# A change to a kernel

A Trainium2 kernel in raw Bass. Each change is traced through the code before it is run; then its result is given, and at the end why.

## The inputs

From the reference program:

~~~python
kernel_name = 'mk_decoder_preln_d1_seqx_r8_6490e1'
~~~

The reference program's inputs, by name, type and shape:

~~~text
x: float32 [16, 128, 256]
ctx_512: float32 [16, 128, 64]
L0_attn_Wr: float32 [256, 256]
L0_attn_br: float32 [256]
L0_attn_Wk: float32 [256, 256]
L0_attn_bk: float32 [256]
L0_attn_Wv: float32 [256, 256]
L0_attn_bv: float32 [256]
L0_attn_Wg: float32 [256, 256]
L0_attn_bg: float32 [256]
L0_attn_Wo: float32 [256, 256]
L0_attn_bo: float32 [256]
L0_attn_ln_g: float32 [256]
L0_attn_ln_b: float32 [256]
L0_attn_maa_k: float32 [256]
L0_attn_maa_v: float32 [256]
L0_attn_maa_r: float32 [256]
L0_attn_maa_g: float32 [256]
L0_attn_time_decay: float32 [32]
L0_attn_time_faaaa: float32 [32]
L0_xattn_Wq: float32 [256, 256]
L0_xattn_Wkv_expand: float32 [512, 64]
L0_xattn_Wout: float32 [256, 256]
L0_ffn_router_w: float32 [8, 256]
L0_ffn_w_gate: float32 [8, 256, 176]
L0_ffn_w_up: float32 [8, 256, 176]
L0_ffn_w_down: float32 [8, 176, 256]
L0_ffn_sw_gate: float32 [256, 704]
L0_ffn_sw_up: float32 [256, 704]
L0_ffn_sw_down: float32 [704, 256]
L0_ffn_shared_gate_w: float32 [256]
~~~

## The kernel

This version passes the check below. Parts that the changes do not touch are left out, as marked.

~~~python
from contextlib import ExitStack
import concourse.bass as bass
from concourse import mybir
F32 = mybir.dt.float32
F32R = mybir.dt.float32r
BF16 = mybir.dt.bfloat16
I32 = mybir.dt.int32
ALU = mybir.AluOpType
ACT = mybir.ActivationFunctionType
AX = mybir.AxisListType.X
P = 128
NEG = -1.0e30
def decoder_layer(nc, x, ctx_in, Wr, br, Wk, bk, Wv, bv, Wg, bg, Wo, bo, ln_g, ln_b,
                  maa_k, maa_v, maa_r, maa_g, time_decay, time_faaaa, Wq, Wkv, Wout,
                  router_w, w_gate, w_up, w_down, sw_gate, sw_up, sw_down, shared_gate_w, out):
    B, T, C = x.shape
    H = time_decay.shape[0]
    N = C // H
    L = ctx_in.shape[2]
    XH = 16
    XD = C // XH
    E, _, I = w_gate.shape
    SI = sw_gate.shape[1]
    KC = C // P
    GB = 4
    NG = B // GB
    GT = GB * T
    HT = GT // 2
    NR = E * I
    NF = NR + SI
    FB = -(-NF // P)
    FP = FB * P
    FN = 2 * FB
    TICKS = FN + 4
    LN_EPS = 1e-5
    GN_EPS = 1e-5 * 64
    assert T == P and KC == 2 and GT == 512 and N == 8 and XD == 16 and NF - (FB - 1) * P == 64
    es = ExitStack()
    with es:
        def sb(name, shape, dt):
            return es.enter_context(nc.sbuf_tensor(name, shape, dt))
        def sb_with_view(name, view, shape):
            at = -(-nc.sbuf_base // 32) * 32
            t = sb(name, shape, F32R)
            return t, nc.alloc_sbuf_tensor_at(view, shape, F32, offset=at)
        def sem(name):
            return es.enter_context(nc.semaphore(name))
        ident = sb("ident", [P, P], F32)
# ... lines 49 to 68 left out
        BR, BK, BG, LNG, LNB, MR, MK, MV, MG = range(9)
# ... lines 70 to 79 left out
        CWS = 3
# ... lines 81 to 89 left out
        A = sb("A", [P, 10240], F32)
# ... lines 91 to 93 left out
        XX = A[:, 2048:3072].rearrange("p (k b t) -> p k b t", k=KC, b=GB)
        vt = tokx
        gact = A[:, 3072:4096].rearrange("p (k n) -> p k n", k=KC)
        VW = 4 * N
# ... lines 98 to 102 left out
        cwT = A[0:E + 1, R2 + 3080:R2 + 3080 + GT]
# ... lines 104 to 106 left out
        QT = GT // 2
        ysb = rT
        def y_part_of(e):
            return A[:, e * QT:(e + 1) * QT]
# ... lines 111 to 120 left out
        S = sb("S", [P, 400], F32)
        taken = [0]
        def small(n, w):
            taken[0] += n * w
            return S[:, taken[0] - n * w:taken[0]].rearrange("p (n w) -> p n w", n=n)
# ... lines 126 to 129 left out
        cw = small(GB, E + 1)
# ... lines 131 to 139 left out
        cwD = nc.dram_tensor("cw_rows", (NG, E + 1, GT), F32, kind="Internal").ap()
        PSB = es.enter_context(nc.psum_tensor("bank", [P, 8, 512], F32))
        PS = [PSB[:, i, :] for i in range(8)]
# ... lines 143 to 180 left out
        xm_ready = sem("xm_ready")
# ... lines 182 to 232 left out
        cw_turned = sem("cw_turned")
        cwT_ready = sem("cwT_ready")
        cw_out = sem("cw_out")
        cwb_in = [sem(f"cwb_in{s}") for s in range(CWS)]
# ... lines 237 to 245 left out
        R_EXP = 14
        R_STEPS = 20
        GN_STEPS = 12
        CONSTS = 2 + 1 + 3 + 1 + 3 * GB + 2 + 2 + E + 1 + 3 + 3
        block = es.enter_context(nc.Block())
        sq = [Wr, Wk, Wv, Wg, None, Wo, Wq, Wout, None]
        W_V, W_KV, W_RT = 2, 4, 8
# ... lines 253 to 257 left out
        W_BANK = [0, 1, 5, 6, 7, 0, 1, 5, 6]
        W_EARLY = 4
        def taken_by_act(n):
            return n + 1 if n < W_V else n
        wd = w_down.rearrange("e i h -> (e i) h")
        RB = NR // P
        SB = SI // P
        FW = [(wGh, wGl, rawG, 0), (wGh, wGl, rawG, 1), (wUh, wUl, rawU, 0), (wUh, wUl, rawU, 1)]
        FD = [(0, 6), (6, RB), (RB, RB + SB)]
        NFW = len(FW) + len(FD) + 1
        def split_part(n, pool_side):
            if n < 4:
                hi, lo, raw, k = FW[n]
                w = slice(FCUT, NF) if pool_side else slice(0, FCUT)
                return hi[:, k, w], lo[:, k, w], raw[:, k, w]
            if n < 7:
                j0, j1 = FD[n - 4]
                cut = j0 + 2 * (j1 - j0) // 3
                w = slice(cut, j1) if pool_side else slice(j0, cut)
                return wDh[:, w, :], wDl[:, w, :], rawD[:, w, :]
            return wDh[0:64, FB - 1, :], wDl[0:64, FB - 1, :], rawD[0:64, FB - 1, :]
        FCUT = 2 * NF // 3
        def split_hi(n):
            if n < 4:
                hi, lo, raw, k = FW[n]
                return hi[:, k, 0:NF], raw[:, k, 0:NF]
            if n < 7:
                j0, j1 = FD[n - 4]
                return wDh[:, j0:j1, :], rawD[:, j0:j1, :]
            return wDh[0:64, FB - 1, :], rawD[0:64, FB - 1, :]
        F_LANDED = [32, 64, 96, 128, 144, 160, 176, 192]
        def expert_rows(j):
            cuts = sorted({j * P, min((j + 1) * P, NF)} | {n * I for n in range(1, E + 1) if j * P < n * I < (j + 1) * P})
            return [(a - j * P, b - j * P, min(a // I, E)) for a, b in zip(cuts, cuts[1:])]
        CW_DMAS = [len(expert_rows(n % FB)) for n in range(FN)]
        def cwb_landed(g, n):
            c = g * FN + n
            return 16 * sum(CW_DMAS[m % FN] for m in range(c % CWS, c + 1, CWS))
        POINTS = ["n0", "n1", "n2", "n3", "n4"] + [f"x{b}{p}" for b in range(GB) for p in "abc"] + ["r0"]
        COUNT = dict(n0=1, n1=2, n2=3, n3=4, n4=1, r0=3)
        for b in range(GB):
            for p in "abc":
                COUNT[f"x{b}{p}"] = 2
        LAST = dict(COUNT, x0a=1, x1a=1, x2a=1, r0=6)
        assert sum(COUNT.values()) == sum(LAST.values()) == TICKS
        def ticks_at(g, point):
            count = LAST if g == NG - 1 else COUNT
            first = sum(count[p] for p in POINTS[:POINTS.index(point)])
            return range(first, first + count[point])
        FIRST_PIECE = POINTS.index("x0a")
        def piece_at(point):
            n = POINTS.index(point) - FIRST_PIECE
            return n if 0 <= n < NFW else None
        @block.sync
        def _(sp):
# ... lines 313 to 334 left out
            for (j0, j1), src in zip(FD, (wd, wd, sw_down)):
                s0 = (j0 - (RB if j0 >= RB else 0)) * P
                sp.dma_start(rawD[:, j0:j1, :], src[s0:s0 + (j1 - j0) * P, :].rearrange("(j p) c -> p j c", p=P)).then_inc(f_in, 16)
            sp.dma_start(rawD[0:64, FB - 1, :], sw_down[SB * P:SI, :]).then_inc(f_in, 16)
            def ffn_tick(f, n):
                c = f * FN + n
                if n < FN:
                    if c >= CWS:
                        sp.wait_ge(h_scaled, c - CWS + 1)
                    for a, b, e in expert_rows(n % FB):
                        hs = slice((n // FB) * HT, (n // FB + 1) * HT)
                        sp.dma_start(cwb[a:b, c % CWS, :], cwD[f, e, hs].partition_broadcast(b - a)).then_inc(cwb_in[c % CWS], 16)
                for half, when in ((0, FB + 5), (1, TICKS - 1)):
                    if n == when:
                        sp.wait_ge(x3_ready, f * 2 + half + 1)
                        bs = slice(f * GB + 2 * half, f * GB + 2 * half + 2)
                        sp.dma_start(out[bs].rearrange("b t c -> t b c"), res[:, f % 2, 2 * half:2 * half + 2, :]).then_inc(out_done, 16)
            def point(g, name):
                if g:
                    for n in ticks_at(g, name):
                        ffn_tick(g - 1, n)
            for g in range(NG):
                sp.wait_ge(ctx_turned, g)
                sp.dma_start(cx[:], ctx_in[g * GB:(g + 1) * GB].rearrange("b t c -> t b c")).then_inc(ctx_arrived, 16)
                if g >= 2:
                    sp.wait_ge(out_done, 32 * (g - 1))
                sp.dma_start(res[:, g % 2], x[g * GB:(g + 1) * GB].rearrange("b t c -> t b c")).then_inc(xres_in, 16)
                for name in ("n0", "n1", "n2", "n3", "n4"):
                    point(g, name)
                if g + 1 < NG:
                    sp.wait_ge(vpad_ready, g * 8 + 8)
                    sp.wait_ge(y_part, g * 8 + 8)
                    sp.dma_start(tokx, x[(g + 1) * GB:(g + 2) * GB].rearrange("b t c -> t b c")).then_inc(x_in, 16)
                for b in range(GB):
                    for p in "abc":
                        point(g, f"x{b}{p}")
                point(g, "r0")
                sp.wait_ge(cwT_ready, g + 1)
                sp.dma_start(cwD[g], cwT).then_inc(cw_out, 16)
                sp.wait_ge(cw_out, 16 * (g + 1))
            for n in range(TICKS):
                ffn_tick(NG - 1, n)
            sp.wait_ge(out_done, 32 * NG)
        @block.gpsimd
        def _(pool):
            done = [0]
            def made(ins):
                done[0] += 1
                ins.then_inc(consts, 1)
                pool.wait_ge(consts, done[0])
# ... lines 385 to 397 left out
            headvar_made = done[0]
            def layer_rstd(s, g):
                i = 0 if s == 0 else 1
                pool.wait_ge(ln_mean[s], g * 4 + 4)
                pool.tensor_scalar(ve[:, i, :], mv[:, i, :, 1], LN_EPS, None, ALU.add).then_inc(ln_var[s], 1)
                pool.wait_ge(ln_var[s], g + 1)
                pool.tensor_tensor(rstd[:, i, :], ve[:, i, :], mhalf[:], ALU.pow).then_inc(ln_rstd[s], 1)
            layer_rstd(0, 0)
            def zero_edge(g):
                if g:
                    pool.wait_ge(o_part, g * 4)
                pool.memset(xnT[:, :, :, 0:1], 0.0).then_inc(edge_zero, 1)
# ... lines 410 to 415 left out
            def receptance(g, u):
                m, b = u // 4, u % 4
                if b == 0:
                    pool.wait_ge(r_ready, g * 2 + m + 1)
                if u == 0:
                    pool.wait_ge(mask_cols, 1)
                    if g:
                        pool.wait_ge(xn_turned[2], g * 4)
                if u >= 2:
                    pool.wait_ge(s_ready, g * 32 + 4 * (u - 1))
                pool.tensor_tensor(rbd[:, u % 2, :, :], rT[:, m, b * T:(b + 1) * T].unsqueeze(1).to_broadcast([P, 4, T]),
                                   mcol[:].unsqueeze(2).to_broadcast([P, 4, T]), ALU.mult).then_inc(rbd_ready, 1)
# ... lines 428 to 456 left out
            for t in (wDh, wDl):
                pool.memset(t[64:P, FB - 1, :].bitcast(F32), 0.0).then_inc(pads, 1)
            pool.wait_ge(pads, 6)
            def ffn_tick(f, n):
                if 2 <= n <= FN + 1:
                    c = f * FN + n - 2
                    pool.wait_ge(h_hi, c + 1)
                    pool.tensor_tensor(hT[:, c % 2, 1, :], hb[:, c % 2, :], hT[:, c % 2, 0, :].bitcast(F32),
                                       ALU.subtract).then_inc(h_lo, 1)
                if 1 <= n <= FN:
                    c = f * FN + n - 1
                    pool.wait_ge(gu_used, c + 1)
                    pool.wait_ge(cwb_in[c % CWS], cwb_landed(f, n - 1))
                    pool.tensor_tensor(hb[:, c % 2, :], hb[:, c % 2, :], cwb[:, c % CWS, :], ALU.mult).then_inc(h_scaled, 1)
            def point(g, name):
                if g:
                    for n in ticks_at(g, name):
                        ffn_tick(g - 1, n)
                elif piece_at(name) is not None and piece_at(name) < NFW - 1:
                    n = piece_at(name)
                    pool.wait_ge(f_hi, n + 1)
                    hi, lo, raw = split_part(n, True)
                    pool.tensor_tensor(lo, raw, hi.bitcast(F32), ALU.subtract).then_inc(f_lo[1], 1)
            for g in range(NG):
# ... lines 481 to 488 left out
                pool.tensor_tensor(res[:, g % 2], res[:, g % 2], boB[:].unsqueeze(1).to_broadcast([P, GB, C]), ALU.add).then_inc(xbo_ready, 1)
                point(g, "n1")
                point(g, "n2")
                layer_rstd(1, g)
                point(g, "n3")
                point(g, "n4")
                for b in range(GB):
                    point(g, f"x{b}a")
                    point(g, f"x{b}b")
                    if b == 1 and g + 1 < NG:
                        layer_rstd(0, g + 1)
                    for i in range(4):
                        pool.wait_ge(p_exp, g * 16 + 4 * b + i + 1)
                        e3 = pex[:, i, :].rearrange("p (h t) -> p h t", h=4)
                        pool.affine_select(out=e3, in_=e3, compare_op=ALU.is_ge, fill=0.0, base=0,
                                           pattern=[[0, 4], [1, T]], channel_multiplier=-1).then_inc(p_ready, 1)
                    point(g, f"x{b}c")
                point(g, "r0")
                layer_rstd(2, g)
                if g + 1 < NG:
                    zero_edge(g + 1)
                    receptance(g + 1, 0)
                    receptance(g + 1, 1)
            for n in range(TICKS):
                ffn_tick(NG - 1, n)
        @block.scalar
        def _(act):
# ... lines 516 to 520 left out
            def take_weight(n, dst):
                act.wait_ge(w_tp, n + 1)
                act.activation(dst, PS[W_BANK[n]][:, :].rearrange("p (i o) -> p i o", i=KC), ACT.Copy).then_inc(w_taken, 1)
            take_weight(0, wA[:, 0])
            take_weight(1, wA[:, 1])
            take_weight(3, wA[:, 3])
            def mixed_input(g):
                act.wait_ge(xn_turned[0], g * 4 + 4)
                act.wait_ge(edge_zero, g + 1)
                act.activation(xnT[:, 0, :, 1:T + 1], PS[2][:, :].rearrange("p (b t) -> p b t", b=GB), ACT.Copy).then_inc(xnT_act, 1)
            def take_rk(g):
                if g == 0:
                    act.wait_ge(row_in, 16 * 8)
                for m in range(2):
                    act.wait_ge(proj_done, g * 8 + m + 1)
                    act.activation(rT[:, m, :], PS[4 if m == 0 else 2][:, :], ACT.Identity, bias=cols[:, BR, m:m + 1]).then_inc(r_ready, 1)
                for m in range(2):
                    act.wait_ge(proj_done, g * 8 + 2 + m + 1)
                    act.activation(kT[:, m, :], PS[3 + m][:, :], ACT.Identity, bias=cols[:, BK, m:m + 1]).then_inc(k_ready, 1)
            def take_g(g):
                for m in range(2):
                    act.wait_ge(proj_done, g * 8 + 6 + m + 1)
                    act.activation(gact[:, m, :], PS[4 if m == 0 else 2][:, :], ACT.Silu, bias=cols[:, BG, m:m + 1]).then_inc(g_ready, 1)
            def pad_v(g, u):
                half, b = u // 4, u % 4
                if u == 0:
                    act.wait_ge(v_ready, g * 2 + 2)
                    if g == 0:
                        act.wait_ge(consts, 2 + 4 + 1)
                if u >= 2:
                    act.wait_ge(y_part, g * 8 + u - 1)
                act.activation(vpad[:, u % 2, :].rearrange("p (h n) -> p h n", n=VW)[:, :, 0:N],
                               vt[:, b, half * P:(half + 1) * P].rearrange("p (h n) -> p h n", n=N), ACT.Copy).then_inc(vpad_ready, 1)
            def take_y(g, e):
                act.wait_ge(y_part, g * 8 + 2 * (e + 1))
                if e:
                    act.wait_ge(var_done, g * 4 + e)
                act.activation(y_part_of(e), PS[4 + e % 2][:, 0:QT], ACT.Copy).then_inc(y_copied, 1)
                act.activation(y_sq, PS[4 + e % 2][:, 0:QT], ACT.Square).then_inc(y_squared, 1)
            def ffn_tick(f, n):
                if 2 <= n <= FN + 1:
                    c = f * FN + n - 2
                    act.wait_ge(h_scaled, c + 1)
                    if c >= 2:
                        act.wait_ge(down_done, c - 1)
                    act.activation(hT[:, c % 2, 0, :], hb[:, c % 2, :], ACT.Copy).then_inc(h_hi, 1)
                if 1 <= n <= FN:
                    c = f * FN + n - 1
                    act.wait_ge(gu_ready, c + 1)
                    if c >= 2:
                        act.wait_ge(h_lo, c - 1)
                    act.activation(hb[:, c % 2, :], PS[5 + c % 2][:, 0:HT], ACT.Silu).then_inc(silu_done, 1)
            def point(g, name):
                if g:
                    for n in ticks_at(g, name):
                        ffn_tick(g - 1, n)
                elif piece_at(name) is not None:
                    n = piece_at(name)
                    act.wait_ge(f_in, F_LANDED[n])
                    if n == 4:
                        act.wait_ge(w_tp, 9)
                    hi, raw = split_hi(n)
                    act.activation(hi, raw, ACT.Copy).then_inc(f_hi, 1)
            mixed_input(0)
            for n in range(2):
# ... lines 586 to 590 left out
            act.wait_ge(w_tp, W_KV + 1)
            act.activation(wK[:], PS[W_BANK[W_KV]][0:L, :], ACT.Copy).then_inc(w_taken, 1)
            take_weight(5, wO[:])
            take_weight(6, wX[:, 0])
            take_weight(7, wX[:, 1])
            act.wait_ge(w_tp, W_RT + 1)
            act.activation(wRh[:], PS[W_BANK[W_RT]][:, 0:KC * (E + 2)].rearrange("p (k e) -> p k e", k=KC), ACT.Copy).then_inc(w_taken, 1)
            for g in range(NG):
                pad_v(g, 0)
# ... lines 600 to 605 left out
                act.wait_ge(ctx_turned, g + 1)
                act.activation(cT, PS[0][0:L, :], ACT.Copy).then_inc(cT_ready, 1)
                point(g, "n0")
                for m in range(2):
# ... lines 610 to 612 left out
                    for w in range(2):
                        act.activation(kbd[:, m, w, :], PS[1 + m][:, :], ACT.Copy, scale=xcol[:, w:w + 1]).then_inc(kbd_ready, 1)
                point(g, "n1")
                point(g, "n2")
                point(g, "n3")
                act.wait_ge(xn_turned[1], g * 4 + 4)
                act.activation(xT1[:, 0, :], PS[1][:, :], ACT.Copy).then_inc(xT1_act, 1)
                point(g, "n4")
                for m in range(2):
                    act.wait_ge(qp_ready, g * 2 + m + 1)
                    act.activation(qT[:, m, :], PS[3 + m][:, :], ACT.Copy, scale=float(XD) ** -0.5).then_inc(q_ready, 1)
                for b in range(GB):
                    point(g, f"x{b}a")
                    act.wait_ge(nm_turned, g * 4 + b + 1)
                    if g == 0 and b == 0:
                        act.wait_ge(consts, CONSTS)
                    act.activation(nmT[0:2 * XH, :], PS[0].bitcast(BF16)[0:2 * XH, 0:P], ACT.Copy).then_inc(nmT_ready, 1)
                    point(g, f"x{b}b")
                    for i in range(4):
                        act.wait_ge(t_ready, g * 16 + 4 * b + i + 1)
                        if i == 0 and b:
                            act.wait_ge(o_part, g * 4 + b)
                        act.activation(pex[:, i, :], PS[i][:, :], ACT.Exp).then_inc(p_exp, 1)
                    point(g, f"x{b}c")
                point(g, "r0")
                if g + 1 < NG:
                    mixed_input(g + 1)
                act.wait_ge(xn_turned[2], g * 4 + 4)
                for k in range(2):
                    act.activation(xTf[:, 0, k, :], PS[k][:, :], ACT.Copy).then_inc(xTf_hi, 1)
                if g + 1 < NG:
                    take_rk(g + 1)
                act.wait_ge(r_step, g * R_STEPS + R_EXP)
                act.activation(r_e[:], r_z[:], ACT.Exp).then_inc(r_exp, 1)
                act.wait_ge(cw_turned, g + 1)
                if g + 1 < NG:
                    act.wait_ge(xm_ready, g * 8 + 16)
                act.activation(cwT, PS[1][0:E + 1, :], ACT.Copy).then_inc(cwT_ready, 1)
                if g + 1 < NG:
                    take_g(g + 1)
            for n in range(TICKS):
                ffn_tick(NG - 1, n)
        @block.tensor
        def _(pe):
            mm = nc.tensor.matmul
            def turn_weight(n):
                pe.wait_ge(w_in[n], 32 if n == W_RT else 16)
                bank = PS[W_BANK[n]]
                if n == W_KV:
# ... lines 662 to 673 left out
            def turn_norm(s, g, src, bank):
                for b in range(GB):
                    pe.wait_ge(xn_ready[s], g * 4 + b + 1)
                    for k in range(KC):
                        last = nc.tensor.transpose(PS[bank + k][:, b * T:(b + 1) * T], src[:, b, k * P:(k + 1) * P], ident[:])
                    last.then_inc(xn_turned[s], 1)
            RING = [4, 2, 3]
            def project(g, i):
                for m in range(2):
                    n = 2 * i + m
                    bank = PS[RING[n % 3]]
                    if n == 0 and g:
                        pe.wait_ge(yT_ready, g * 4)
                    elif n == 3 or n == 4:
                        pe.wait_ge(r_ready, g * 2 + n - 2)
                    elif n == 5 or n == 6:
                        pe.wait_ge(k_ready, g * 2 + n - 4)
                    elif n == 7:
                        pe.wait_ge(v_ready, g * 2 + 1)
                    for k in range(KC):
                        c = 2 * i + k
                        pe.wait_ge(xm_ready, g * 8 + c + 1)
                        if i == 2:
                            for b in range(2):
                                t = slice((2 * m + b) * T, (2 * m + b + 1) * T)
                                last = mm(bank[:, b * C:(b + 1) * C], xm[:, c % 4, t], wA[:, i, k, :],
                                          start=k == 0 and b == 0, stop=k == 1, skip_group_check=True)
                        else:
                            last = mm(bank[:, :], wA[:, i, k, m * P:(m + 1) * P], xm[:, c % 4, :], start=k == 0, stop=k == 1)
                    last.then_inc(proj_done, 1)
            def three(out_ap, wh, wl, xh, xl, start, stop, skip=False):
                mm(out_ap, wh, xh, start=start, stop=False, skip_group_check=skip)
                mm(out_ap, wh, xl, start=False, stop=False, skip_group_check=skip)
                return mm(out_ap, wl, xh, start=False, stop=stop, skip_group_check=skip)
            def gate_up(f, n):
                c, hf, j = f * FN + n, n // FB, n % FB
                js, t = slice(j * P, (j + 1) * P), slice(hf * HT, (hf + 1) * HT)
                if n == 0:
                    pe.wait_ge(xTf_hi, f * 2 + 2)
                    pe.wait_ge(xTf_lo, f * 2 + 2)
                if c >= 2:
                    pe.wait_ge(gu_used, c - 1)
                for a, wh, wl in ((0, wGh, wGl), (HT, wUh, wUl)):
                    for k in range(KC):
                        last = three(PS[5 + c % 2][:, a:a + HT], wh[:, k, js], wl[:, k, js], xTf[:, 0, k, t], xTf[:, 1, k, t],
                                     k == 0, k == 1, True)
                last.then_inc(gu_ready, 1)
            def down(f, n):
                c, hf, j = f * FN + n, n // FB, n % FB
                if j == 0 and c:
                    pe.wait_ge(x3_ready, f * 2 + hf)
                pe.wait_ge(h_lo, c + 1)
                hi, lo = hT[:, c % 2, 0, :], hT[:, c % 2, 1, :]
                for b in range(2):
                    t = slice(b * T, (b + 1) * T)
                    o = PS[7][:, b * C:(b + 1) * C]
                    mm(o, hi[:, t], wDh[:, j, :], start=(j == 0 and b == 0), stop=False, skip_group_check=True)
                    mm(o, hi[:, t], wDl[:, j, :], start=False, stop=False, skip_group_check=True)
                    last = mm(o, lo[:, t], wDh[:, j, :], start=False, stop=j == FB - 1, skip_group_check=True)
                last.then_inc(down_done, 1)
            def ffn_tick(f, n):
                if n < FN:
                    gate_up(f, n)
                if 3 <= n < FN + 3:
                    down(f, n - 3)
            def point(g, name):
                if g:
                    for n in ticks_at(g, name):
                        ffn_tick(g - 1, n)
# ... lines 743 to 756 left out
            for g in range(NG):
                def scores(u):
                    m, t = u // 4, slice((u % 4) * T, (u % 4 + 1) * T)
                    if u == 0:
                        if g == 0:
                            pe.wait_ge(w_taken, taken_by_act(8))
                            pe.wait_ge(router_lo, 1)
                        else:
                            pe.wait_ge(cwT_ready, g)
                        pe.wait_ge(g_ready, g * 2 + 2)
                        pe.wait_ge(v_ready, g * 2 + 2)
                    if u == 0 or u == 4:
# ... lines 769 to 775 left out
                def mixed(u):
                    b, e = u % 4, u // 2
                    if u % 2 == 0:
                        if e >= 2:
                            pe.wait_ge(y_squared, g * 4 + e - 1)
                        elif e == 1 and g >= 2:
                            pe.wait_ge(gu_used, (g - 1) * FN)
                    pe.wait_ge(vpad_ready, g * 8 + u + 1)
                    pe.wait_ge(pt_ready, g * 32 + 4 * u + 4)
# ... lines 785 to 790 left out
                def variance(e):
                    m, pair = e // 2, e % 2
                    if e == 0 and g >= 2:
                        pe.wait_ge(gu_used, (g - 1) * FN)
                    pe.wait_ge(y_squared, g * 4 + e + 1)
                    for q in range(2):
                        b = 2 * pair + q
                        last = mm(PS[6][32 * b:32 * b + 32, 0:P], headvar[:, m, :], y_sq[:, q * T:(q + 1) * T],
                                  start=m == 0, stop=m == 1, skip_group_check=True)
                    last.then_inc(var_done, 1)
# ... lines 801 to 834 left out
                def out_projection(src, ready, w, banks, done):
                    for q in range(2):
                        for k in range(KC):
                            if q == 0:
                                pe.wait_ge(*ready[k])
                            for b in range(2):
                                t = slice((2 * q + b) * T, (2 * q + b + 1) * T)
                                last = mm(PS[banks[q]][:, b * C:(b + 1) * C], src[:, k, t], w[:, k, :], start=k == 0 and b == 0,
                                          stop=k == 1, skip_group_check=True)
                        last.then_inc(done, 1)
                out_projection(gact, [(y_gated, g * 2 + 1), (y_gated, g * 2 + 2)], wO, (4, 0), wo_ready)
                point(g, "n3")
                turn_norm(1, g, tok1, 1)
                point(g, "n4")
                pe.wait_ge(xT1_act, g + 1)
                pe.wait_ge(xT1_dve, g + 1)
                for m in range(2):
# ... lines 852 to 870 left out
                def turn_maxima(b):
                    pe.wait_ge(nm_ready, g * 4 + b + 1)
                    nc.tensor.transpose(PS[0].bitcast(BF16)[0:2 * XH, 0:P], nm2[:].rearrange("p z h -> p (z h)"),
                                        identb[:]).then_inc(nm_turned, 1)
                def key_scores(b):
                    t = slice(b * T, (b + 1) * T)
                    pe.wait_ge(nmT_ready, g * 4 + b + 1)
                    for i in range(4):
                        for h in range(4):
                            mm(PS[i][:, h * T:(h + 1) * T], selc[:, 4 * i + h:4 * i + h + 1].to_broadcast([P, P]), nmT[:],
                               start=h == 0, stop=False, skip_group_check=True)
                    for h in range(4):
                        for i in range(4):
                            rows = slice(32 * i, 32 * i + 32)
                            last = mm(PS[i][:, h * T:(h + 1) * T], kbd[rows, h // 2, h % 2, t], qT[rows, h // 2, t], start=False, stop=True,
                                      skip_group_check=True)
                            if h == 3:
                                last.then_inc(t_ready, 1)
                def attend(b):
                    pe.wait_ge(p_ready, g * 16 + 4 * b + 4)
                    if b:
                        pe.wait_ge(yT_ready, g * 4 + b)
                    for m in range(2):
                        for s in range(2):
                            for w in range(2):
                                for i in range(4):
                                    v = xvp[:, b, 8 * m + 2 * i + w, :] if s == 0 else onesp[:, w, :]
                                    a = (2 * s + m) * T
                                    last = mm(PS[4][32 * i:32 * i + 32, a:a + T], v, pex[:, i, (2 * m + w) * T:(2 * m + w + 1) * T],
                                              start=w == 0, stop=w == 1, skip_group_check=True)
                    last.then_inc(o_part, 1)
# ... lines 902 to 906 left out
                    key_scores(b)
                    point(g, f"x{b}c")
                    attend(b)
                pe.wait_ge(yT_ready, g * 4 + 4)
                out_projection(yT, [(yT_ready, g * 4 + 4), (yT_ready, g * 4 + 4)], wX[:, 1], (0, 1), wout_ready)
                if g + 1 < NG:
                    turn_norm(0, g + 1, tokx, 2)
                point(g, "r0")
                turn_norm(2, g, tok2, 0)
                if g + 1 < NG:
                    project(g + 1, 0)
                    project(g + 1, 1)
                for b in range(GB):
                    t = slice(b * T, (b + 1) * T)
# ... lines 921 to 928 left out
                last.then_inc(route_ready, 1)
                if g + 1 < NG:
                    project(g + 1, 2)
                pe.wait_ge(cw_ready, g + 1)
                for b in range(GB):
                    last = nc.tensor.transpose(PS[1][0:E + 1, b * T:(b + 1) * T], cw[:, b, :], ident[:])
                last.then_inc(cw_turned, 1)
                if g + 1 < NG:
                    project(g + 1, 3)
                if g == 0:
                    pe.wait_ge(pads, 6)
                    pe.wait_ge(f_lo[0], NFW)
# ... lines 941 to 944 left out
        def _(dve):
            tt, ts, stt = nc.vector.tensor_tensor, nc.vector.tensor_scalar, nc.vector.scalar_tensor_tensor
            def pair(bank):
                return bank[:, :].rearrange("p (b c) -> p b c", b=2)
            def layer_stats(s, g, src):
                i = 0 if s == 0 else 1
                for b in range(GB):
                    nc.vector.bn_stats(st[:, i, b, :], src[:, b, :]).then_inc(ln_stats[s], 1)
                dve.wait_ge(ln_stats[s], g * 4 + GB)
                for b in range(GB):
                    nc.vector.bn_aggr(mv[:, i, b, :], st[:, i, b, :]).then_inc(ln_mean[s], 1)
            def layer_apply(s, g, src, dst):
                i = 0 if s == 0 else 1
                dve.wait_ge(ln_rstd[s], g + 1)
                for b in range(GB):
                    ts(dst[:, b, :], src[:, b, :], mv[:, i, b, 0:1], rstd[:, i, b:b + 1], ALU.subtract, ALU.mult).then_inc(xn_ready[s], 1)
# ... lines 961 to 965 left out
            def decay_args(n):
                hs = slice(n * H // 2, (n + 1) * H // 2)
                tt(decay[:, hs, :], dist.unsqueeze(1).to_broadcast([P, H // 2, P]), td[:, hs].unsqueeze(2).to_broadcast([P, H // 2, P]),
                   ALU.mult).then_inc(decay_arg, 1)
            layer_apply(0, 0, tokx, tokx)
            def input_differences(g):
                dve.wait_ge(xn_turned[0], g * 4 + 4)
                dve.wait_ge(edge_zero, g + 1)
                nc.vector.tensor_copy(xnT[:, 1, :, 1:T + 1], PS[3][:, :].rearrange("p (b t) -> p b t", b=GB)).then_inc(xnT_dve, 1)
                dve.wait_ge(xnT_act, g + 1)
                tt(XX[:, 0], xnT[:, 0, :, 0:T], xnT[:, 0, :, 1:T + 1], ALU.subtract).then_inc(xx_ready, 1)
                dve.wait_ge(xnT_dve, g + 1)
                tt(XX[:, 1], xnT[:, 1, :, 0:T], xnT[:, 1, :, 1:T + 1], ALU.subtract).then_inc(xx_ready, 1)
            def mixed_input(g, c):
                i, k = c // 2, c % 2
                if c < 2:
                    dve.wait_ge(xx_ready, g * 2 + c + 1)
                if c >= 4:
                    dve.wait_ge(proj_done, g * 8 + 2 * (i - 2) + 2)
                stt(xm[:, c % 4, :].rearrange("p (b t) -> p b t", b=GB), XX[:, k], cols[:, MR + i, k:k + 1],
                    xnT[:, k, :, 1:T + 1], ALU.mult, ALU.add).then_inc(xm_ready, 1)
            def take_v(g):
                for q in range(2):
                    dve.wait_ge(proj_done, g * 8 + 4 + q + 1)
                    if q == 0:
                        dve.wait_ge(xm_ready, g * 8 + 8)
                        if g == 0:
                            dve.wait_ge(head_step, 5)
                    tt(vt[:, 2 * q:2 * q + 2, :], pair(PS[2 if q == 0 else 3]), bvB[:].unsqueeze(1).to_broadcast([P, 2, C]),
                       ALU.add).then_inc(v_ready, 1)
            def decay_diagonal(n):
                dve.wait_ge(decay_cut, n + 1)
                for h in range(n * H // 2, (n + 1) * H // 2):
                    stt(decay[:, h, :], ident[:], tf[:, h:h + 1], decay[:, h, :], ALU.mult, ALU.add).then_inc(decay_ready, 1)
            input_differences(0)
            dve.wait_ge(row_in, 16 * 8)
# ... lines 1002 to 1037 left out
            tt(wRl[:], PS[W_BANK[W_RT]][:, 0:KC * (E + 2)].rearrange("p (k e) -> p k e", k=KC), wRh[:].bitcast(F32),
               ALU.subtract).then_inc(router_lo, 1)
            def ffn_tick(f, n):
                if n - 4 in (FB - 1, FN - 1):
                    half = (n - 4) // FB
                    dve.wait_ge(down_done, f * FN + (half + 1) * FB)
                    r = res[:, f % 2, 2 * half:2 * half + 2, :]
                    tt(r, pair(PS[7]), r, ALU.add).then_inc(x3_ready, 1)
                if 1 <= n <= FN:
                    c = f * FN + n - 1
                    dve.wait_ge(silu_done, c + 1)
                    tt(hb[:, c % 2, :], hb[:, c % 2, :], PS[5 + c % 2][:, HT:GT], ALU.mult).then_inc(gu_used, 1)
            def point(g, name):
                if g:
                    for n in ticks_at(g, name):
                        ffn_tick(g - 1, n)
                elif piece_at(name) is not None:
                    n = piece_at(name)
                    dve.wait_ge(f_hi, n + 1)
                    hi, lo, raw = split_part(n, False)
                    tt(lo, raw, hi.bitcast(F32), ALU.subtract).then_inc(f_lo[0], 1)
            for g in range(NG):
                X = res[:, g % 2]
                def weigh(u, i):
                    first = 16 * (u // 4) + 4 * i
                    if g == 0 and i == 0 and u % 4 == 0:
                        dve.wait_ge(decay_ready, (u // 4 + 1) * H // 2)
                    if u == 1 and i == 2 and g:
                        dve.wait_ge(cw_out, 16 * g)
                    dve.wait_ge(s_ready, g * 32 + 4 * u + i + 1)
                    if u >= 2 and i == 0:
                        dve.wait_ge(y_part, g * 8 + u - 1)
                    tt(att[:, (u % 2) * 4 + i, :].rearrange("p (j t) -> p j t", j=4), PS[i][:, :].rearrange("p (j t) -> p j t", j=4),
                       decay[:, first:first + 4, :], ALU.mult).then_inc(pt_ready, 1)
# ... lines 1072 to 1117 left out
                for q in range(2):
                    dve.wait_ge(wo_ready, g * 2 + q + 1)
                    tt(X[:, 2 * q:2 * q + 2, :], pair(PS[4 if q == 0 else 0]), X[:, 2 * q:2 * q + 2, :], ALU.add).then_inc(x1_ready, 1)
                dve.wait_ge(x1_ready, g * 2 + 2)
                layer_stats(1, g, X)
                layer_apply(1, g, X, tok1)
                point(g, "n3")
                dve.wait_ge(xn_turned[1], g * 4 + 4)
                nc.vector.tensor_copy(xT1[:, 1, :], PS[2][:, :]).then_inc(xT1_dve, 1)
                point(g, "n4")
                def maxima(b):
                    dve.wait_ge(x_scored, g * 32 + 8 * b + 8)
                    nc.vector.tensor_reduce(nm[:].rearrange("p (i h) -> p i h", i=4), PSB[:, 0:4, :].rearrange("p i (h t) -> p i h t", h=4),
                                            AX, ALU.max, negate=True).then_inc(max_ready, 1)
                    dve.wait_ge(max_ready, g * 4 + b + 1)
                    if g or b:
                        dve.wait_ge(nm_turned, g * 4 + b)
                    nc.vector.tensor_copy(nm2[:, 0, :], nm[:]).then_inc(nm_hi, 1)
                    dve.wait_ge(nm_hi, g * 4 + b + 1)
                    tt(nm2[:, 1, :], nm[:], nm2[:, 0, :], ALU.subtract).then_inc(nm_ready, 1)
                def attended(b):
                    dve.wait_ge(o_part, g * 4 + b + 1)
                    nc.vector.reciprocal(rec, PS[4][:, 2 * P:4 * P]).then_inc(rec_ready, 1)
                    dve.wait_ge(rec_ready, g * 4 + b + 1)
                    tt(yT[:, :, b * T:(b + 1) * T], PS[4][:, 0:2 * P].rearrange("p (m t) -> p m t", m=KC),
                       rec.rearrange("p (m t) -> p m t", m=KC), ALU.mult).then_inc(yT_ready, 1)
                for b in range(GB):
# ... lines 1145 to 1149 left out
                    point(g, f"x{b}b")
                    if b == 2 and g + 1 < NG:
                        layer_apply(0, g + 1, tokx, tokx)
                    point(g, f"x{b}c")
                    attended(b)
                for q in range(2):
                    dve.wait_ge(wout_ready, g * 2 + q + 1)
                    tt(X[:, 2 * q:2 * q + 2, :], pair(PS[q]), X[:, 2 * q:2 * q + 2, :], ALU.add).then_inc(x2_ready, 1)
                dve.wait_ge(x2_ready, g * 2 + 2)
                layer_stats(2, g, X)
                point(g, "r0")
                if g + 1 < NG:
                    input_differences(g + 1)
                layer_apply(2, g, X, tok2)
                if g + 1 < NG:
                    for c in range(4):
                        mixed_input(g + 1, c)
                for k in range(2):
# ... lines 1168 to 1173 left out
                def step(ins):
                    steps[0] += 1
                    ins.then_inc(r_step, 1)
                    dve.wait_ge(r_step, g * R_STEPS + steps[0])
                def over(a, n):
                    return a.unsqueeze(2).to_broadcast([P, GB, n])
# ... lines 1180 to 1201 left out
                assert steps[0] == R_STEPS, steps[0]
                nc.vector.tensor_copy(cw[:, :, E:E + 1], r_w[:, :, 1:2]).then_inc(cw_ready, 1)
                if g + 1 < NG:
                    take_v(g + 1)
# ... lines 1206 to 1208 left out
INPUTS = ['x', 'ctx_512', 'L0_attn_Wr', 'L0_attn_br', 'L0_attn_Wk', 'L0_attn_bk', 'L0_attn_Wv', 'L0_attn_bv', 'L0_attn_Wg',
# ... lines 1210 to 1213 left out
def kernel(**inputs):
# ... lines 1215 to 1219 left out
    for name in INPUTS:
        a = np.ascontiguousarray(inputs[name])
        arrays[f"in_{name}"] = a
        args.append(nc.dram_tensor(f"in_{name}", a.shape, mybir.dt.from_np(a.dtype), kind="ExternalInput").ap())
    shape = inputs['x'].shape
    args.append(nc.dram_tensor("out_x", shape, F32, kind="ExternalOutput").ap())
# ... lines 1226 to 1229 left out
~~~

## The check

Each version is built for the chip and then run in the instruction-level simulator with its race detector on. The run must end, and the outputs must be finite and agree with the reference within bounds. A version can fail by a data race, a semaphore race, a deadlock, NaN or inf, wrong values, a read of memory that it has not written, or a refusal by the build. The simulator fills memory that was never written with NaN and refuses most reads of bytes that still belong to an earlier tile.

## Change 1, to the kernel above

~~~diff
--- before.py
+++ after.py
@@ -31,7 +31,7 @@
     FB = -(-NF // P)
     FP = FB * P
     FN = 2 * FB
-    TICKS = FN + 4
+    TICKS = FN + 3
     LN_EPS = 1e-5
     GN_EPS = 1e-5 * 64
     assert T == P and KC == 2 and GT == 512 and N == 8 and XD == 16 and NF - (FB - 1) * P == 64
@@ -293,12 +293,12 @@
         def cwb_landed(g, n):
             c = g * FN + n
             return 16 * sum(CW_DMAS[m % FN] for m in range(c % CWS, c + 1, CWS))
-        POINTS = ["n0", "n1", "n2", "n3", "n4"] + [f"x{b}{p}" for b in range(GB) for p in "abc"] + ["r0"]
-        COUNT = dict(n0=1, n1=2, n2=3, n3=4, n4=1, r0=3)
+        POINTS = ["n0", "n1", "n2", "n3", "n4", "n5"] + [f"x{b}{p}" for b in range(GB) for p in "abc"] + ["y0", "r0", "r1"]
+        COUNT = dict(n0=1, n1=2, n2=3, n3=2, n4=2, n5=2, y0=1, r0=3, r1=1)
         for b in range(GB):
-            for p in "abc":
-                COUNT[f"x{b}{p}"] = 2
-        LAST = dict(COUNT, x0a=1, x1a=1, x2a=1, r0=6)
+            for p, k in (("a", 2), ("b", 1), ("c", 2)):
+                COUNT[f"x{b}{p}"] = k
+        LAST = dict(COUNT, n2=2, n5=1, r0=5)
         assert sum(COUNT.values()) == sum(LAST.values()) == TICKS
         def ticks_at(g, point):
             count = LAST if g == NG - 1 else COUNT
@@ -344,7 +344,7 @@
                     for a, b, e in expert_rows(n % FB):
                         hs = slice((n // FB) * HT, (n // FB + 1) * HT)
                         sp.dma_start(cwb[a:b, c % CWS, :], cwD[f, e, hs].partition_broadcast(b - a)).then_inc(cwb_in[c % CWS], 16)
-                for half, when in ((0, FB + 5), (1, TICKS - 1)):
+                for half, when in ((0, FB + 8), (1, TICKS - 1)):
                     if n == when:
                         sp.wait_ge(x3_ready, f * 2 + half + 1)
                         bs = slice(f * GB + 2 * half, f * GB + 2 * half + 2)
@@ -359,7 +359,7 @@
                 if g >= 2:
                     sp.wait_ge(out_done, 32 * (g - 1))
                 sp.dma_start(res[:, g % 2], x[g * GB:(g + 1) * GB].rearrange("b t c -> t b c")).then_inc(xres_in, 16)
-                for name in ("n0", "n1", "n2", "n3", "n4"):
+                for name in ("n0", "n1", "n2", "n3", "n4", "n5"):
                     point(g, name)
                 if g + 1 < NG:
                     sp.wait_ge(vpad_ready, g * 8 + 8)
@@ -368,7 +368,9 @@
                 for b in range(GB):
                     for p in "abc":
                         point(g, f"x{b}{p}")
+                point(g, "y0")
                 point(g, "r0")
+                point(g, "r1")
                 sp.wait_ge(cwT_ready, g + 1)
                 sp.dma_start(cwD[g], cwT).then_inc(cw_out, 16)
                 sp.wait_ge(cw_out, 16 * (g + 1))
@@ -458,15 +460,15 @@
                 pool.memset(t[64:P, FB - 1, :].bitcast(F32), 0.0).then_inc(pads, 1)
             pool.wait_ge(pads, 6)
             def ffn_tick(f, n):
-                if 2 <= n <= FN + 1:
-                    c = f * FN + n - 2
+                if 1 <= n <= FN:
+                    c = f * FN + n - 1
                     pool.wait_ge(h_hi, c + 1)
                     pool.tensor_tensor(hT[:, c % 2, 1, :], hb[:, c % 2, :], hT[:, c % 2, 0, :].bitcast(F32),
                                        ALU.subtract).then_inc(h_lo, 1)
-                if 1 <= n <= FN:
-                    c = f * FN + n - 1
+                if n < FN:
+                    c = f * FN + n
                     pool.wait_ge(gu_used, c + 1)
-                    pool.wait_ge(cwb_in[c % CWS], cwb_landed(f, n - 1))
+                    pool.wait_ge(cwb_in[c % CWS], cwb_landed(f, n))
                     pool.tensor_tensor(hb[:, c % 2, :], hb[:, c % 2, :], cwb[:, c % CWS, :], ALU.mult).then_inc(h_scaled, 1)
             def point(g, name):
                 if g:
@@ -492,6 +494,7 @@
                 layer_rstd(1, g)
                 point(g, "n3")
                 point(g, "n4")
+                point(g, "n5")
                 for b in range(GB):
                     point(g, f"x{b}a")
                     point(g, f"x{b}b")
@@ -503,10 +506,13 @@
                         pool.affine_select(out=e3, in_=e3, compare_op=ALU.is_ge, fill=0.0, base=0,
                                            pattern=[[0, 4], [1, T]], channel_multiplier=-1).then_inc(p_ready, 1)
                     point(g, f"x{b}c")
-                point(g, "r0")
-                layer_rstd(2, g)
+                point(g, "y0")
                 if g + 1 < NG:
                     zero_edge(g + 1)
+                layer_rstd(2, g)
+                point(g, "r0")
+                point(g, "r1")
+                if g + 1 < NG:
                     receptance(g + 1, 0)
                     receptance(g + 1, 1)
             for n in range(TICKS):
@@ -558,14 +564,14 @@
                 act.activation(y_part_of(e), PS[4 + e % 2][:, 0:QT], ACT.Copy).then_inc(y_copied, 1)
                 act.activation(y_sq, PS[4 + e % 2][:, 0:QT], ACT.Square).then_inc(y_squared, 1)
             def ffn_tick(f, n):
-                if 2 <= n <= FN + 1:
-                    c = f * FN + n - 2
+                if 1 <= n <= FN:
+                    c = f * FN + n - 1
                     act.wait_ge(h_scaled, c + 1)
                     if c >= 2:
                         act.wait_ge(down_done, c - 1)
                     act.activation(hT[:, c % 2, 0, :], hb[:, c % 2, :], ACT.Copy).then_inc(h_hi, 1)
-                if 1 <= n <= FN:
-                    c = f * FN + n - 1
+                if n < FN:
+                    c = f * FN + n
                     act.wait_ge(gu_ready, c + 1)
                     if c >= 2:
                         act.wait_ge(h_lo, c - 1)
@@ -615,9 +621,10 @@
                 point(g, "n1")
                 point(g, "n2")
                 point(g, "n3")
+                point(g, "n4")
                 act.wait_ge(xn_turned[1], g * 4 + 4)
                 act.activation(xT1[:, 0, :], PS[1][:, :], ACT.Copy).then_inc(xT1_act, 1)
-                point(g, "n4")
+                point(g, "n5")
                 for m in range(2):
                     act.wait_ge(qp_ready, g * 2 + m + 1)
                     act.activation(qT[:, m, :], PS[3 + m][:, :], ACT.Copy, scale=float(XD) ** -0.5).then_inc(q_ready, 1)
@@ -634,9 +641,11 @@
                             act.wait_ge(o_part, g * 4 + b)
                         act.activation(pex[:, i, :], PS[i][:, :], ACT.Exp).then_inc(p_exp, 1)
                     point(g, f"x{b}c")
-                point(g, "r0")
+                point(g, "y0")
                 if g + 1 < NG:
                     mixed_input(g + 1)
+                point(g, "r0")
+                point(g, "r1")
                 act.wait_ge(xn_turned[2], g * 4 + 4)
                 for k in range(2):
                     act.activation(xTf[:, 0, k, :], PS[k][:, :], ACT.Copy).then_inc(xTf_hi, 1)
@@ -644,12 +653,10 @@
                     take_rk(g + 1)
                 act.wait_ge(r_step, g * R_STEPS + R_EXP)
                 act.activation(r_e[:], r_z[:], ACT.Exp).then_inc(r_exp, 1)
-                act.wait_ge(cw_turned, g + 1)
-                if g + 1 < NG:
-                    act.wait_ge(xm_ready, g * 8 + 16)
-                act.activation(cwT, PS[1][0:E + 1, :], ACT.Copy).then_inc(cwT_ready, 1)
                 if g + 1 < NG:
                     take_g(g + 1)
+                act.wait_ge(cw_turned, g + 1)
+                act.activation(cwT, PS[6][0:E + 1, :], ACT.Copy).then_inc(cwT_ready, 1)
             for n in range(TICKS):
                 ffn_tick(NG - 1, n)
         @block.tensor
@@ -734,8 +741,8 @@
             def ffn_tick(f, n):
                 if n < FN:
                     gate_up(f, n)
-                if 3 <= n < FN + 3:
-                    down(f, n - 3)
+                if 2 <= n < FN + 2:
+                    down(f, n - 2)
             def point(g, name):
                 if g:
                     for n in ticks_at(g, name):
@@ -761,8 +768,6 @@
                         if g == 0:
                             pe.wait_ge(w_taken, taken_by_act(8))
                             pe.wait_ge(router_lo, 1)
-                        else:
-                            pe.wait_ge(cwT_ready, g)
                         pe.wait_ge(g_ready, g * 2 + 2)
                         pe.wait_ge(v_ready, g * 2 + 2)
                     if u == 0 or u == 4:
@@ -792,6 +797,8 @@
                     m, pair = e // 2, e % 2
                     if e == 0 and g >= 2:
                         pe.wait_ge(gu_used, (g - 1) * FN)
+                    if e == 0 and g:
+                        pe.wait_ge(cwT_ready, g)
                     pe.wait_ge(y_squared, g * 4 + e + 1)
                     for q in range(2):
                         b = 2 * pair + q
@@ -844,8 +851,9 @@
                         last.then_inc(done, 1)
                 out_projection(gact, [(y_gated, g * 2 + 1), (y_gated, g * 2 + 2)], wO, (4, 0), wo_ready)
                 point(g, "n3")
+                point(g, "n4")
                 turn_norm(1, g, tok1, 1)
-                point(g, "n4")
+                point(g, "n5")
                 pe.wait_ge(xT1_act, g + 1)
                 pe.wait_ge(xT1_dve, g + 1)
                 for m in range(2):
@@ -907,12 +915,14 @@
                     key_scores(b)
                     point(g, f"x{b}c")
                     attend(b)
+                point(g, "y0")
                 pe.wait_ge(yT_ready, g * 4 + 4)
                 out_projection(yT, [(yT_ready, g * 4 + 4), (yT_ready, g * 4 + 4)], wX[:, 1], (0, 1), wout_ready)
                 if g + 1 < NG:
                     turn_norm(0, g + 1, tokx, 2)
                 point(g, "r0")
                 turn_norm(2, g, tok2, 0)
+                point(g, "r1")
                 if g + 1 < NG:
                     project(g + 1, 0)
                     project(g + 1, 1)
@@ -929,12 +939,11 @@
                 last.then_inc(route_ready, 1)
                 if g + 1 < NG:
                     project(g + 1, 2)
+                    project(g + 1, 3)
                 pe.wait_ge(cw_ready, g + 1)
                 for b in range(GB):
-                    last = nc.tensor.transpose(PS[1][0:E + 1, b * T:(b + 1) * T], cw[:, b, :], ident[:])
+                    last = nc.tensor.transpose(PS[6][0:E + 1, b * T:(b + 1) * T], cw[:, b, :], ident[:])
                 last.then_inc(cw_turned, 1)
-                if g + 1 < NG:
-                    project(g + 1, 3)
                 if g == 0:
                     pe.wait_ge(pads, 6)
                     pe.wait_ge(f_lo[0], NFW)
@@ -1038,13 +1047,13 @@
             tt(wRl[:], PS[W_BANK[W_RT]][:, 0:KC * (E + 2)].rearrange("p (k e) -> p k e", k=KC), wRh[:].bitcast(F32),
                ALU.subtract).then_inc(router_lo, 1)
             def ffn_tick(f, n):
-                if n - 4 in (FB - 1, FN - 1):
-                    half = (n - 4) // FB
+                if n - 3 in (FB - 1, FN - 1):
+                    half = (n - 3) // FB
                     dve.wait_ge(down_done, f * FN + (half + 1) * FB)
                     r = res[:, f % 2, 2 * half:2 * half + 2, :]
                     tt(r, pair(PS[7]), r, ALU.add).then_inc(x3_ready, 1)
-                if 1 <= n <= FN:
-                    c = f * FN + n - 1
+                if n < FN:
+                    c = f * FN + n
                     dve.wait_ge(silu_done, c + 1)
                     tt(hb[:, c % 2, :], hb[:, c % 2, :], PS[5 + c % 2][:, HT:GT], ALU.mult).then_inc(gu_used, 1)
             def point(g, name):
@@ -1120,11 +1129,12 @@
                     tt(X[:, 2 * q:2 * q + 2, :], pair(PS[4 if q == 0 else 0]), X[:, 2 * q:2 * q + 2, :], ALU.add).then_inc(x1_ready, 1)
                 dve.wait_ge(x1_ready, g * 2 + 2)
                 layer_stats(1, g, X)
+                point(g, "n3")
                 layer_apply(1, g, X, tok1)
-                point(g, "n3")
+                point(g, "n4")
                 dve.wait_ge(xn_turned[1], g * 4 + 4)
                 nc.vector.tensor_copy(xT1[:, 1, :], PS[2][:, :]).then_inc(xT1_dve, 1)
-                point(g, "n4")
+                point(g, "n5")
                 def maxima(b):
                     dve.wait_ge(x_scored, g * 32 + 8 * b + 8)
                     nc.vector.tensor_reduce(nm[:].rearrange("p (i h) -> p i h", i=4), PSB[:, 0:4, :].rearrange("p i (h t) -> p i h t", h=4),
@@ -1152,15 +1162,17 @@
                         layer_apply(0, g + 1, tokx, tokx)
                     point(g, f"x{b}c")
                     attended(b)
+                point(g, "y0")
                 for q in range(2):
                     dve.wait_ge(wout_ready, g * 2 + q + 1)
                     tt(X[:, 2 * q:2 * q + 2, :], pair(PS[q]), X[:, 2 * q:2 * q + 2, :], ALU.add).then_inc(x2_ready, 1)
                 dve.wait_ge(x2_ready, g * 2 + 2)
                 layer_stats(2, g, X)
-                point(g, "r0")
                 if g + 1 < NG:
                     input_differences(g + 1)
+                point(g, "r0")
                 layer_apply(2, g, X, tok2)
+                point(g, "r1")
                 if g + 1 < NG:
                     for c in range(4):
                         mixed_input(g + 1, c)
~~~

### Trace

1. Hunks in order.
   - `TICKS` becomes FN+3.
   - The `POINTS`, `COUNT` and `LAST` tables change, adding points n5, y0 and r1.
   - SP: the first `out` store moves to tick FB+8, and calls for n5, y0 and r1 are added.
   - Pool: `h_lo` handles chunk n-1 and `h_scaled` chunk n. `zero_edge` and `layer_rstd(2)` move ahead of r0.
   - ACT: `h_hi` handles chunk n-1 and silu chunk n. `mixed_input` moves ahead of r0 and `take_g` ahead of the `cwT` copy. The `xm_ready` wait goes, and the copy now reads PS[6].
   - PE: `down(f, n - 2)`. `scores` loses its `cwT_ready` wait and `variance` gains it. `project(g + 1, 3)` moves ahead of the `cw` transposes, which now write PS[6].
   - DVE: x3 comes at n-3 and `gu_used` handles chunk n. n3, n4, n5, y0, r0 and r1 are re-placed.

2. Counts. The old `COUNT` sums to 1+2+3+4+1+24+3 = 38, so FN = 34 and FB = 17. The new one is 12 for n0..n5, 4*(2+1+2) = 20, then 1+3+1, giving 37. `LAST` is 10+20+1+5+1 = 37. TICKS = 37, so the assert holds. `FIRST_PIECE` becomes 6, and NFW = 4+3+1 = 8 pieces still map to x0a..x2b. n5 gives -1 and y0 gives 12, both None.

3. Can the shorter pipeline lock up? Tick n, chunk n:
   - PE issues `gate_up(n)` after `gu_used >= c-1`.
   - ACT silu waits `gu_ready c+1`.
   - DVE waits `silu_done c+1`.
   - Pool scales after `gu_used c+1`.
   - At tick n+1 ACT makes hi after `h_scaled`, and Pool makes lo after `h_hi`.
   - PE takes `down(n)` at tick n+2 after `h_lo c+1`.

   At tick 0 ACT runs only silu 0, DVE only its product 0, and Pool only scale 0. At tick 1 ACT runs hi(0), then silu(1). Tick 34 has hi(33) and lo(33), tick 35 `down(33)`, and tick 36 the last x3. Each wait names work placed in an earlier or equal tick on its producer, and no cycle appears.

4. Are hb and hT slots reused too early? silu chunk c writes `hb[:, c % 2]` after `h_lo >= c-1`, so chunk c-2 has been read by Pool, and Pool's read followed ACT's `h_hi`. The hi write of chunk c waits `down_done >= c-1`, so chunk c-2 has left hT. Both are closed by those waits.

5. PS[7] between halves. `down(17)` runs at tick 19 and waits `x3_ready, f*2+1`. DVE raises that at tick 19 (19-3 = 16) after `down_done` f*34+17, which PE gave at tick 18. `down(33)` runs at 35 and x3 at 36. SP waits `x3_ready` at ticks 25 and 36, at or after DVE's ticks 19 and 36. The first `down` now falls in n1 rather than n2. Whether left-out lines 801 to 834 use PS[7] there cannot be read.

6. cwb: SP loads chunk c after `h_scaled >= c-2`, meaning chunk c-3 has been consumed. Pool waits `cwb_landed(f, n)` for the same chunk. With CWS = 3 this is consistent.

7. The moved group-boundary work.
   - DVE's `input_differences(g+1)` before r0 needs `xn_turned[0]` (PE turns before r0), `edge_zero` (Pool, now just after y0) and `xnT_act` (ACT, before r0). All three producers precede r0.
   - `layer_rstd(2)` before r0 on Pool needs the stats, which DVE makes before r0.
   - ACT writes xTf after `xn_turned[2]`, and PE turns tok2 after r0, which holds `gate_up(33)`. The Trainium skill says matmuls complete in program order, so the old xTf reads are over.

8. Does the removed `xm_ready, g*8+16` wait leave `cwT` open? `take_g(g+1)` now comes first and waits `proj_done` up to (g+1)*8+8. PE's `project(g+1, 3)` waited `xm_ready` (g+1)*8+8, which is the same number. The order survives whenever g+1 < NG, the only case in which it existed.

9. Does `project(g+1, 3)` ahead of `cw_ready` lock? Its n=7 waits `v_ready`, given by DVE's `take_v(g+1)` after the router steps. Those need `route_ready` (already issued by PE) and ACT's `r_exp`, which stands before `take_g`. `take_v` needs `proj_done` from project 2. No wait there depends on `cw_turned`, so this clears.

10. PS[6] before the transposes. Chunk 33 of f = g-1 used PS[6] (c odd). PE's `down(33)` waited `h_lo`, which follows `h_hi`, `h_scaled` and `gu_used`, and so also silu. The bank is free of FFN readers when the `cw` transposes write it.

11. PS[6] after the transposes, for g+1 < NG. ACT reads `PS[6][0:E + 1, :]` on `cw_turned`. The next printed PE writer is `variance(0)` of group g+1, with the new `pe.wait_ge(cwT_ready, g)`, which in terms of the new g covers the previous copy. `gate_up` of tick 1 follows in n1. PS[1] in `scores` no longer needs that wait: the xTf reads of PS[1] feed the router, and PE waited `cw_ready`. The lines of `route` itself are left out.

12. PS[6] after the transposes, for g = NG-1. No group follows and so no `variance`. PE goes from `last.then_inc(cw_turned, 1)` to the tail ticks of `ffn_tick(NG - 1, n)`. The only printed guards in between are for `g == 0` (`pads`, `f_lo[0]`). With f = NG-1:
   - tick 0: c = 34f, even, PS[5]. It waits `xTf_hi` and `xTf_lo` at 2f+2, both met before routing.
   - tick 1: c = 34f+1, odd, PS[6]. It waits `gu_used >= c-1 = 34f`, which counts chunks up to 34f-1, all of the previous group and long done. If f were 0, c = 1 would have no wait at all.
   - `down(0)` first appears at tick 2, too late to help.

   `gate_up(f, 1)` writes `PS[5 + c % 2][:, a:a + HT]`, columns 0..511 of all partitions of PS[6], the bytes ACT's `act.activation(cwT, PS[6][0:E + 1, :], ACT.Copy)` reads.

13. Could another edge order ACT's read before that write? `cwT_ready` goes to SP, and PE waits on it only in `variance`. The first tail wait that follows ACT's tail work is `gu_used >= 34f+1` at tick 2, via silu(0), which stands behind the copy. That is one chunk too late. Lines 941 to 944 lie between the `f_lo[0]` wait and `def _(dve)`. They must hold the tail loop and the block header, and the diff adds no wait there. Before the change the copy read PS[1], which the tail never touches.

14. Effect. Twelve matmuls of 256 columns (2 sides, 2 k, 3 products) separate the transposes from the PS[6] write, so timing may let the copy finish first. Nothing makes it so. The Trainium skill states that TensorE writing and ScalarE reading one bank and quadrant at once is a collision and is not arbitrated. A detector that follows semaphores sees a read and a write unordered.

15. Weighing. The tick pipeline, counts and moved waits hold up. The one fault is the last group's `cwT` copy from PS[6] against `gate_up(NG-1, 1)`, unordered on every schedule. No deadlock or build refusal is seen ahead of it. The forecast is a data race on PSUM bank 6 at the start of the tail.

Verdict before the run: it fails with a data race (chance of passing: 9 in 100).

### Result

The version failed with a data race.

~~~text
PsumBankConflict: PSUM bank conflict (core 0): Activation READ(bank) and the earlier PE WRITE(bank) both use PSUM bank 6, partitions 0-31, and nothing orders them: the earlier instruction is PE instruction #4232 and engine Activation is only synchronized with PE instructions through #4214.
Prior Instruction I-7883 :  PE Matmult out=[dt.float32@bank_set+3072:[[4096, 128], [1, 256]]] in=[dt.float32r@xTf_set+512:[[2048, 128], [1, 256]], dt.float32r@wGl_set+2304:[[4352, 128], [1, 128]]] start_tensor_calc=False stop_tensor_calc=True tile_size=(128, 128) tile_position=(0, 0) 
Current Instruction I-2632 : ACT Activation wait:S[cw_turned]>=4 out=[dt.float32@A_set+9224:[[10240, 9], [1, 512]]] in=[dt.float32@bank_set+3072:[[4096, 9], [1, 512]], 0, 1, 0] func=ActivationFunctionType.Copy  update:S[cwT_ready]++1
~~~

## Trying a fix

Step 12 found it: the PE write #4232 is the sixth matmul of `gate_up(NG-1, 1)`, 12 + 6 past the last transpose, #4214. Activation's read, on `cw_turned` 4, is the `cwT` copy. PE needs `cwT_ready` before chunk 1, where PS[6] is first reused.

~~~diff
--- before.py
+++ after.py
@@ -721,4 +721,6 @@
                 if c >= 2:
                     pe.wait_ge(gu_used, c - 1)
+                if n == 1:
+                    pe.wait_ge(cwT_ready, f + 1)
                 for a, wh, wl in ((0, wGh, wGl), (HT, wUh, wUl)):
                     for k in range(KC):
~~~

The tail now waits for `cwT_ready` 4 before it writes PS[6]; chunk 0 in PS[5] stays free. ACT's copy needs only the transposes and `take_g`, whose projections PE issued earlier, so no cycle arises. In earlier groups the wait asks for f+1, given before ACT's loop enters the next group's iteration. The main risk is a hidden later fault in the tail, such as PS[7] or `res`; the printed waits there look complete. Chance of passing: 90 in 100.

The patched version passed the check.

The pass confirms that waiting for `cwT_ready` before chunk 1 closes the conflict, though the patched version was not run on a chip. It cures the fault. In the last group the copy does not follow `take_g`, which stands under `if g + 1 < NG`. The patch gives up the overlap of the copy with chunk 1. The wait could also stand after the transposes for the last group, but would hold chunk 0 too.

## Why change 1 failed

The rule comes from the Trainium skill's PSUM page: a TensorE write and a ScalarE read on one bank and quadrant are not arbitrated, so a semaphore has to keep them apart. Before the change the copy read `PS[1]`, which the tail never writes, so the last group needed no wait.

On a chip an overlap raises an error and can corrupt the read, and a late copy would read gate sums. Not run there.

The trace in hindsight. The forecast of a data race was right. Step 12 decided it, by separating the last group, which has no `variance` after it, and finding that chunk 1's `gu_used` wait counts only earlier chunks. Step 13 closed the remaining edge.

Step 11 placed `variance` ahead of tick 1, although its call is not printed; the patched version's wait in `gate_up` does not depend on that order. Step 13 inferred the tail loop from left-out lines, which the message bears out. Step 5 left the use of `PS[7]` in left-out lines open; the patched version keeps that pipeline, and the check found nothing there.

To carry over. When a handoff moves to another PSUM bank and its release wait sits in the next iteration's code, check the last iteration separately: list the banks that the tail loop writes and the first tail wait that covers the reader.
